# A change to a kernel

A Trainium2 kernel in raw Bass. Each change is traced through the code before it is run; then its result is given, and at the end why.

## The inputs

From the reference program:

~~~python
kernel_name = 'mk_gnn_resnorm_d2_gnn_r8_3ee653'
~~~

The reference program's inputs, by name, type and shape:

~~~text
x: float32 [6250, 64]
src: int32 [200000]
dst: int32 [200000]
edge_type_32: int32 [200000]
edge_weight: float32 [200000]
L0_gnn_weight: float32 [4, 64, 64]
L0_gnn_w_comp: float32 [32, 4]
L0_gnn_bias: float32 [64]
L1_gnn_W: float32 [64, 64]
L1_gnn_b: float32 [64]
~~~

## The kernel

This version passes the check below. Parts that the changes do not touch are left out, as marked.

~~~python
import concourse.bass as bass
from concourse import mybir
from contextlib import ExitStack
N = 6250
E = 200000
D = 64
R = 32
B = 4
P = 128
CH = 8
U = 3
WIN = 48
CHUNKS = -(-E // P)
ITERS = CHUNKS // (CH * U)
TAIL = CHUNKS - ITERS * CH * U
GROUPS = ITERS * U + 1
# ... lines 17 to 27 stand in the diff
assert 0 < TAIL <= CH and TILES == BATCH * BATCHES and GROUPS <= 2 * P
LAST = N - (TILES - 1) * P
def gnn_two_layers(nc, x, src, dst, etype, eweight, w0, w_comp, bias0, w1, bias1, out):
    f32 = mybir.dt.float32
    i32 = mybir.dt.int32
    ALU = mybir.AluOpType
    ACT = mybir.ActivationFunctionType
    AX = mybir.AxisListType
    table = nc.dram_tensor("x1_table", (TILES * P, D), f32, kind="Internal").ap()
    edge_arrays = (src, dst, etype, eweight)
    SRC, DST, TYPE, WEIGHT = range(4)
    ctx = ExitStack()
    with ctx:
        def sb(name, shape, dt=f32):
            return ctx.enter_context(nc.sbuf_tensor(name, shape, dt))
        def pb(name, shape):
            return ctx.enter_context(nc.psum_tensor(name, shape, f32))
        def sem(name):
            return ctx.enter_context(nc.semaphore(name))
        ident = sb("ident", [P, P])
        ones = sb("ones", [P, P])
        type_iota_sb = sb("type_iota_sb", [P, R])
        win_iota_sb = sb("win_iota_sb", [P, WIN])
        win_steps = sb("win_steps", [P, EXTRA])
# ... lines 52 to 57 stand in the diff
        max_span = sb("max_span", [P, 1])
        further = sb("further", [P, EXTRA])
        n_further = sb("n_further", [P, 1])
        n_passes = sb("n_passes", [1, 1], i32)
        edges = sb("edges", [P, 4, CHUNKS])
        local_dst = sb("local_dst", [P, CHUNKS])
# ... lines 64 to 95 stand in the diff
        dve_ps = pb("dve_ps", [P, 512])
        type_iota = dve_ps[:, 0:R]
        win_iota = dve_ps[:, R:R + WIN]
        hits = dve_ps[:, 128:128 + CH * WIN].rearrange("p (c w) -> p c w", c=CH)
        sums_ps = [pb(f"sums_ps{s}", [P, 512]) for s in range(U)]
        node_ps = pb("node_ps", [P, 512])
        x_loaded = sem("x_loaded")
        params_loaded = sem("params_loaded")
        dst_loaded = sem("dst_loaded")
        consts_ready = sem("consts_ready")
        pool_step = sem("pool_step")
        params_zeroed = sem("params_zeroed")
        diag_ready = sem("diag_ready")
        bases_spread = sem("bases_spread")
        passes_ready = sem("passes_ready")
        start_step = sem("start_step")
# ... lines 112 to 117 stand in the diff
        gathers_begun = sem("gathers_begun")
        rows_gathered = [sem(f"rows_gathered{s}") for s in range(U)]
        types_hot = sem("types_hot")
        types_turned = sem("types_turned")
        types_copied = sem("types_copied")
        coefs_ready = sem("coefs_ready")
        dst_local = sem("dst_local")
        hits_ready = sem("hits_ready")
        coefs_weighted = sem("coefs_weighted")
        factors_ready = sem("factors_ready")
        group_summed = sem("group_summed")
# ... lines 129 to 146 stand in the diff
        def chunks_of(g):
# ... lines 148 to 189 stand in the diff
            nc.gpsimd.memset(ident[:, :], 0.0).then_inc(pool_step, 1)
            pool.wait_ge(pool_step, 2)
            nc.gpsimd.affine_select(out=ident[:, :], in_=ident[:, :], compare_op=ALU.not_equal, fill=1.0, base=0,
                                    pattern=[[-1, P]], channel_multiplier=1).then_inc(consts_ready, 1)
            nc.gpsimd.iota(type_iota_sb[:, :], pattern=[[1, R]], base=0, channel_multiplier=0,
                           allow_small_or_imprecise_dtypes=True).then_inc(consts_ready, 1)
            nc.gpsimd.iota(win_iota_sb[:, :], pattern=[[1, WIN]], base=0, channel_multiplier=0,
                           allow_small_or_imprecise_dtypes=True).then_inc(consts_ready, 1)
# ... lines 198 to 208 stand in the diff
                pool.wait_ge(idx_ready, step + 1)
                pool.sem_inc(gathers_begun, 1)
                for j in range(chunks):
                    pool.indirect_dma_start(gathered_rows[:, s, j, 0:D], None, rows,
                                            bass.IndirectOffsetOnAxis(ap=idx[:, s, j:j + 1], axis=0)
                                            ).then_inc(rows_gathered[s], 16)
# ... lines 215 to 221 stand in the diff
                        for s in range(U):
                            gather_group(step0 + i * U + s, s, CH, rows)
# ... lines 224 to 241 stand in the diff
                act.wait_ge(group_summed, step + 1)
                nc.scalar.copy(idx[:, s, 0:chunks], edges[:, SRC, bass.ds(g * CH, chunks)]).then_inc(idx_ready, count)
                if layer == 0:
                    act.wait_ge(types_turned, step + 1)
                    for h in range(-(-chunks // 4)):
# ... lines 247 to 266 stand in the diff
            pe.wait_ge(consts_ready, 5)
            turned = 0
            for a in (SRC, DST, TYPE, WEIGHT):
                if a == WEIGHT:
                    pe.wait_ge(rows_loaded[a], 32)
# ... lines 272 to 293 stand in the diff
            def look_up_coefs(step, s, chunks, count):
                pe.wait_ge(types_hot, step + 1)
                for h in range(-(-chunks // 4)):
                    n = min(4, chunks - 4 * h)
                    last = nc.tensor.transpose(types_ps[0:n * R, h * P:h * P + P],
                                               type_hot[:, s, 4 * h:4 * h + n, :].rearrange("p c r -> p (c r)"),
                                               ident[:, :])
                last.then_inc(types_turned, count)
                pe.wait_ge(types_copied, step + 1)
                pe.wait_ge(coefs_weighted, step + 1)
                for h in range(-(-chunks // 4)):
                    n = min(4, chunks - 4 * h)
                    last = nc.tensor.matmul(coefs_ps[:, 4 * h * B:(4 * h + n) * B], type_hot_t[0:n * R, h, :],
                                            wc_blocks[0:n * R, 0:n * B], start=True, stop=True)
                last.then_inc(coefs_ready, count)
            def sum_group(layer, step, s, use, chunks, count):
                pe.wait_ge(rows_gathered[s], use)
                pe.wait_ge(factors_ready, step + 2)
# ... lines 312 to 320 stand in the diff
                last.then_inc(group_summed, count)
            for layer in range(2):
                with pe.Fori(0, passes) as k:
                    kk = k + passes if layer else k
                    step0 = kk * STEPS
                    use0 = [kk * PER_PASS[s] for s in range(U)]
                    def front(i, s, chunks, count):
                        if layer == 0:
                            look_up_coefs(step0 + i * U + s, s, chunks, count)
                    def back(i, s, chunks, count):
                        sum_group(layer, step0 + i * U + s, s, use0[s] + i * WHOLE + 16 * chunks, chunks, count)
                    front(0, 0, CH, 1)
                    front(0, 1, CH, 1)
                    front(0, 2, CH, 1)
                    back(0, 0, CH, 1)
                    with pe.Fori(1, ITERS) as i:
                        for s in range(U):
                            front(i, s, CH, 1)
                            if s < 2:
                                back(i - 1, s + 1, CH, 1)
                            else:
                                back(i, 0, CH, 1)
                    front(ITERS, 0, TAIL, U)
                    back(ITERS - 1, 1, CH, 1)
# ... lines 345 to 369 stand in the diff
                        if t % 4 == 3 or t == TILES - 1:
                            last.then_inc(x1_turned, 1)
        @block.vector
# ... lines 373 to 381 stand in the diff
            nc.vector.memset(lo[:, 1:2], 0.0).then_inc(start_step, 1)
            nc.vector.memset(hi[:, 1:2], 0.0).then_inc(start_step, 1)
            dve.wait_ge(start_step, 2)
            dve.wait_ge(dst_loaded, 48)
            for h in range(2):
                n = P if h == 0 else GROUPS - P
                nc.vector.tensor_reduce(lo[0:n, h:h + 1], dst_by_group[0:n, h, :], AX.X, ALU.min).then_inc(start_step, 1)
                nc.vector.tensor_reduce(hi[0:n, h:h + 1], dst_by_group[0:n, h, :], AX.X, ALU.max).then_inc(start_step, 1)
            dve.wait_ge(start_step, 6)
            nc.vector.tensor_tensor(span[:, :], hi[:, :], lo[:, :], ALU.subtract).then_inc(start_step, 1)
            dve.wait_ge(start_step, 7)
            dve.wait_ge(consts_ready, 5)
            for h in range(2):
                nc.vector.tensor_scalar(diag[:, h, :], ident[:, :], lo[:, h:h + 1], None, ALU.mult).then_inc(diag_ready, 1)
                nc.vector.tensor_scalar(diag[:, 2 + h, :], ident[:, :], span[:, h:h + 1], None, ALU.mult).then_inc(diag_ready, 1)
            nc.vector.tensor_copy(type_iota, type_iota_sb[:, :])
            nc.vector.tensor_copy(win_iota, win_iota_sb[:, :]).then_inc(start_step, 1)
            dve.wait_ge(bases_spread, 1)
            nc.vector.tensor_reduce(max_span[:, :], node_ps[:, 256:256 + GROUPS], AX.X, ALU.max).then_inc(start_step, 1)
            dve.wait_ge(start_step, 9)
            nc.vector.tensor_scalar(further[:, :], win_steps[:, :], max_span[:, 0:1], None, ALU.is_le).then_inc(start_step, 1)
            dve.wait_ge(start_step, 10)
            nc.vector.tensor_reduce(n_further[:, :], further[:, :], AX.X, ALU.add).then_inc(start_step, 1)
# ... lines 405 to 415 stand in the diff
                dve.wait_ge(group_summed, step + 1)
                cols = bass.ds(g * CH, chunks)
                if layer == 0:
                    nc.vector.tensor_tensor(type_hot[:, s, 0:chunks, :],
                                            edges[:, TYPE, cols].unsqueeze(2).to_broadcast([P, chunks, R]),
                                            type_iota.unsqueeze(1).to_broadcast([P, chunks, R]),
                                            ALU.is_equal).then_inc(types_hot, count)
                dve.wait_ge(factors_ready, step + 1)
                nc.vector.tensor_tensor(hits[:, 0:chunks, :], win_iota.unsqueeze(1).to_broadcast([P, chunks, WIN]),
                                        local_dst[:, cols].unsqueeze(2).to_broadcast([P, chunks, WIN]),
                                        ALU.is_equal).then_inc(hits_ready, count)
                if layer == 0:
                    dve.wait_ge(coefs_ready, step + 1)
                    nc.vector.tensor_tensor(coef_w[:, s, 0:chunks, :],
                                            coefs_ps[:, 0:chunks * B].rearrange("p (c b) -> p c b", b=B),
                                            edges[:, WEIGHT, cols].unsqueeze(2).to_broadcast([P, chunks, B]),
                                            ALU.mult).then_inc(coefs_weighted, count)
                    dve.wait_ge(coefs_weighted, step + 2)
                    dve.wait_ge(hits_ready, step + 1)
                    nc.vector.tensor_tensor(factors[:, s, 0:chunks, :, :],
                                            hits[:, 0:chunks, :].unsqueeze(2).to_broadcast([P, chunks, B, WIN]),
                                            coef_w[:, s, 0:chunks, :].unsqueeze(3).to_broadcast([P, chunks, B, WIN]),
                                            ALU.mult).then_inc(factors_ready, count)
                else:
                    dve.wait_ge(hits_ready, step + 1)
                    nc.vector.tensor_tensor(factors[:, s, 0:chunks, 0, :], hits[:, 0:chunks, :],
                                            edges[:, WEIGHT, cols].unsqueeze(2).to_broadcast([P, chunks, WIN]),
                                            ALU.mult).then_inc(factors_ready, count)
            def add_window(layer, step, g, s, count):
                node = dve.value_load(base_int[0:1, bass.ds(g, 1)], min_val=0, max_val=N)
# ... lines 446 to 458 stand in the diff
                nc.vector.tensor_tensor(local_dst[:, 0:whole].rearrange("p (g c) -> p g c", c=CH),
                                        edges[:, DST, 0:whole].rearrange("p (g c) -> p g c", c=CH),
                                        first_base[:, 0:GROUPS - 1].unsqueeze(2).to_broadcast([P, GROUPS - 1, CH]),
                                        ALU.subtract).then_inc(base_ready, 1)
# ... lines 463 to 468 stand in the diff
                    dve.wait_ge(base_ready, kk * 3 + 4 + 4 * layer)
                    def front(i, s, chunks, count):
                        weigh(layer, step0 + i * U + s, i * U + s, s, chunks, count)
                    def back(i, s, count):
                        add_window(layer, step0 + i * U + s, i * U + s, s, count)
# ... lines 474 to 481 stand in the diff
                            front(i, s, CH, 1)
                            if s < 2:
                                back(i - 1, s + 1, 1)
                            else:
                                back(i, 0, 1)
                    front(ITERS, 0, TAIL, U)
                    back(ITERS - 1, 1, 1)
                    back(ITERS - 1, 2, 1)
                    back(ITERS, 0, U)
                    dve.wait_ge(window_added, step0 + STEPS + FREE)
                    nc.vector.tensor_scalar(base[:, :], base[:, :], float(WIN), float(N), ALU.add, ALU.min).then_inc(base_ready, 1)
# ... lines 493 to 551 stand in the diff
    import numpy as _np
    import concourse.bacc as _bacc
    from concourse import mybir as _mybir
    from concourse.bass_utils import run_bass_kernel_spmd as _run
    nc = _bacc.Bacc("TRN2", target_bir_lowering=False, num_devices=1)
    arrays, args = {}, []
    for name in _INS:
        a = _np.ascontiguousarray(inputs[name])
        if name in _FILL:
            a = _np.concatenate([a, _np.full((CHUNKS * P - E,), _FILL[name], a.dtype)])
        arrays[f"in_{name}"] = a
        args.append(nc.dram_tensor(f"in_{name}", a.shape, _mybir.dt.from_np(a.dtype), kind="ExternalInput").ap())
    y = nc.dram_tensor("out_y", (N, D), _mybir.dt.float32, kind="ExternalOutput").ap()
# ... lines 565 to 567 left out
~~~

## The check

Each version is built for the chip and then run in the instruction-level simulator with its race detector on. The run must end, and the outputs must be finite and agree with the reference within bounds. A version can fail by a data race, a semaphore race, a deadlock, NaN or inf, wrong values, a read of memory that it has not written, or a refusal by the build. The simulator fills memory that was never written with NaN and refuses most reads of bytes that still belong to an earlier tile.

## Change 1, to the kernel above

~~~diff
--- before.py
+++ after.py
@@ -17,11 +17,14 @@
 BLOCKS = -(-CHUNKS // P)
 LEFT = CHUNKS - (BLOCKS - 1) * P
 TURN = 4
+TURNS = -(-BLOCKS // TURN)
 STEPS = (ITERS + 1) * U
 TILES = -(-N // P)
 NPAD = TILES * P + WIN
 BATCH = 7
 BATCHES = TILES // BATCH
+HALF = B // 2
+PARTS = [(0, 3), (3, BATCHES)]
 EXTRA = -(-N // WIN)
 EPS = 1e-5
 TINY = 1.1754943508222875e-38
@@ -52,6 +55,8 @@
         lo = sb("lo", [P, 2])
         hi = sb("hi", [P, 2])
         span = sb("span", [P, 2])
+        dst_by_group = sb("dst_by_group", [P, 2, P * CH], i32)
+        diag = sb("diag", [P, 4, P])
         first_base = sb("first_base", [P, GROUPS])
         base = sb("base", [1, GROUPS])
         base_int = sb("base_int", [1, GROUPS], i32)
@@ -64,32 +69,34 @@
         idx = sb("idx", [P, U, CH], i32)
         gathered_rows = sb("gathered_rows", [P, U, CH, D + 16])
         type_hot = sb("type_hot", [P, U, CH, R])
-        diag = type_hot[:, :, :, :].rearrange("p s c r -> p (s c r)")[:, 0:4 * P].rearrange("p (d q) -> p d q", d=4)
         type_hot_t = sb("type_hot_t", [P, 2, P])
         coef_w = sb("coef_w", [P, U, CH, B])
         factors = sb("factors", [P, U, CH, B, WIN])
-        dst_by_group = factors[:, :, :, :, :].rearrange("p s c b w -> p (s c b w)")[:, 0:2 * P * CH] \
-            .bitcast(i32).rearrange("p (h e) -> p h e", h=2)
         wc_blocks = sb("wc_blocks", [P, 4 * B])
-        w0_sb = sb("w0_sb", [D + 1, B, D])
-        w1_sb = sb("w1_sb", [D + 1, D + 1])
+        w0_sb = sb("w0_sb", [P, HALF, D])
+        w1_sb = sb("w1_sb", [D + 1, D])
+        deg_col = sb("deg_col", [D + 1, 1])
+        bias0_bc = sb("bias0_bc", [P, D])
+        neg_bias0 = sb("neg_bias0", [P, D])
         bias1_bc = sb("bias1_bc", [P, D])
         x_nodes = sb("x_nodes", [P, TILES, D])
         edge_rows = sb("edge_rows", [P, 4, BLOCKS, P])
         room = edge_rows[:, :, :, :].rearrange("p a t e -> p (a t e)")
         x1_nodes = room[:, 0:TILES * (D + 1)].rearrange("p (t f) -> p t f", f=D + 1)
-        y_nodes = room[:, TILES * (D + 1):TILES * (2 * D + 1)].rearrange("p (t f) -> p t f", f=D)
-        acc0 = sb("acc0", [D + 1, B, NPAD])
-        acc1 = acc0[:, 0, :]
-        h_nodes = sb("h_nodes", [P, BATCH, D])
-        stats = sb("stats", [P, BATCH, 6])
-        mean_var = sb("mean_var", [P, BATCH, 2])
-        var_eps = sb("var_eps", [P, BATCH])
-        std = sb("std", [P, BATCH])
-        rstd = sb("rstd", [P, BATCH])
-        has_deg = sb("has_deg", [P, BATCH])
-        safe_deg = sb("safe_deg", [P, BATCH])
-        inv_deg = sb("inv_deg", [P, BATCH])
+        h_nodes = room[:, TILES * (D + 1):TILES * (2 * D + 1)].rearrange("p (t f) -> p t f", f=D)
+        xb_nodes = sb("xb_nodes", [P, TILES, D])
+        acc0 = sb("acc0", [P, HALF, NPAD])
+        acc1 = acc0[0:D + 1, 0, :]
+        stats = sb("stats", [P, TILES, 6])
+        mean = sb("mean", [P, TILES])
+        half_diff = sb("half_diff", [P, TILES])
+        var_eps = sb("var_eps", [P, TILES])
+        std = sb("std", [P, TILES])
+        rstd = sb("rstd", [P, TILES])
+        newton = sb("newton", [P, TILES])
+        neg_mean_rstd = sb("neg_mean_rstd", [P, TILES])
+        has_deg = sb("has_deg", [P, TILES])
+        inv_deg = sb("inv_deg", [P, TILES])
         types_ps = pb("types_ps", [P, 512])
         coefs_ps = pb("coefs_ps", [P, 512])
         turn_ps = [types_ps, coefs_ps]
@@ -112,6 +119,8 @@
         base_ready = sem("base_ready")
         rows_loaded = [sem(f"rows_loaded{a}") for a in range(4)]
         rows_are_float = [sem(f"rows_are_float{a}") for a in range(3)]
+        sources_ready = sem("sources_ready")
+        acc_zeroed = sem("acc_zeroed")
         rows_turned = sem("rows_turned")
         edges_ready = sem("edges_ready")
         idx_ready = sem("idx_ready")
@@ -129,18 +138,24 @@
         window_added = sem("window_added")
         nodes_out = sem("nodes_out")
         nodes_read = sem("nodes_read")
+        nodes_added = sem("nodes_added")
+        degs_out = sem("degs_out")
+        deg_step = sem("deg_step")
+        stats_ready = sem("stats_ready")
         norm_step = sem("norm_step")
         var_ready = sem("var_ready")
         std_ready = sem("std_ready")
-        x1_ready = sem("x1_ready")
+        norm_ready = sem("norm_ready")
+        bias_ready = sem("bias_ready")
+        bias_added = sem("bias_added")
+        part_a_normed = sem("part_a_normed")
+        part_b_normed = sem("part_b_normed")
         x1_turned = sem("x1_turned")
         self_added = sem("self_added")
         x1_stored = sem("x1_stored")
-        y_ready = sem("y_ready")
         y_stored = sem("y_stored")
-        bias_added = sem("bias_added")
         block = ctx.enter_context(nc.Block())
-        N_PARAMS = 4 + 1 + 1 + 1 + 1
+        N_PARAMS = 4 + 2 + 1 + 2
         WHOLE = 16 * CH
         PER_PASS = [ITERS * WHOLE + (16 * TAIL if s == 0 else 0) for s in range(U)]
         FREE = U
@@ -148,42 +163,43 @@
             return TAIL if g == GROUPS - 1 else CH
         def weight_of(tail):
             return U if tail else 1
+        def load_rows(queue, a):
+            to = edge_rows[:, a, :, :] if a == WEIGHT else edge_rows[:, a, :, :].bitcast(i32)
+            rows = edge_arrays[a].rearrange("(c e) -> c e", e=P)
+            whole = (BLOCKS - 1) * P
+            queue.dma_start(to[:, 0:BLOCKS - 1, :], rows[0:whole, :].rearrange("(t p) e -> p t e", p=P)).then_inc(rows_loaded[a], 16)
+            queue.dma_start(to[0:LEFT, BLOCKS - 1, :], rows[whole:CHUNKS, :]).then_inc(rows_loaded[a], 16)
         @block.sync
         def _(sp):
-            def load_rows(a):
-                to = edge_rows[:, a, :, :] if a == WEIGHT else edge_rows[:, a, :, :].bitcast(i32)
-                rows = edge_arrays[a].rearrange("(c e) -> c e", e=P)
-                whole = (BLOCKS - 1) * P
-                sp.dma_start(to[:, 0:BLOCKS - 1, :], rows[0:whole, :].rearrange("(t p) e -> p t e", p=P)).then_inc(rows_loaded[a], 16)
-                sp.dma_start(to[0:LEFT, BLOCKS - 1, :], rows[whole:CHUNKS, :]).then_inc(rows_loaded[a], 16)
             sp.dma_start(dst_by_group[:, 0, :], dst[0:P * P * CH].rearrange("(g e) -> g e", g=P)).then_inc(dst_loaded, 16)
             rest = GROUPS - 1 - P
             sp.dma_start(dst_by_group[0:rest, 1, :],
                          dst[P * P * CH:(GROUPS - 1) * P * CH].rearrange("(g e) -> g e", g=rest)).then_inc(dst_loaded, 16)
             sp.dma_start(dst_by_group[rest:rest + 1, 1, :],
                          dst[(CHUNKS - CH) * P:CHUNKS * P].rearrange("(g e) -> g e", g=1)).then_inc(dst_loaded, 16)
-            for a in (SRC, DST, TYPE, WEIGHT):
-                load_rows(a)
+            for a in (DST, TYPE, WEIGHT):
+                load_rows(sp, a)
             sp.wait_ge(params_zeroed, 1)
             for j in range(4):
                 sp.dma_start(wc_blocks[R * j:R * j + R, B * j:B * j + B], w_comp[:, :]).then_inc(params_loaded, 16)
-            sp.dma_start(w0_sb[0:D, :, :], w0.rearrange("b i o -> i b o")).then_inc(params_loaded, 16)
-            sp.dma_start(w0_sb[D:D + 1, 0, :], bias0.rearrange("(a o) -> a o", a=1)).then_inc(params_loaded, 16)
-            sp.dma_start(w1_sb[0:D, 0:D], w1[:, :]).then_inc(params_loaded, 16)
+            for h in range(2):
+                sp.dma_start(w0_sb[D * h:D * h + D, :, :], w0[HALF * h:HALF * h + HALF].rearrange("b i o -> i b o")).then_inc(params_loaded, 16)
+            sp.dma_start(w1_sb[0:D, :], w1[:, :]).then_inc(params_loaded, 16)
+            sp.dma_start(bias0_bc[:, :], bias0.rearrange("(a o) -> a o", a=1).to_broadcast([P, D])).then_inc(params_loaded, 16)
             sp.dma_start(bias1_bc[:, :], bias1.rearrange("(a o) -> a o", a=1).to_broadcast([P, D])).then_inc(params_loaded, 16)
             sp.dma_start(x_nodes[:, 0:TILES - 1, :], x[0:(TILES - 1) * P, :].rearrange("(t p) f -> p t f", p=P)).then_inc(x_loaded, 16)
             sp.dma_start(x_nodes[0:LAST, TILES - 1, :], x[(TILES - 1) * P:N, :]).then_inc(x_loaded, 16)
-            for b in range(BATCHES):
-                sp.wait_ge(x1_ready, b + 1)
-                sp.dma_start(table[b * BATCH * P:(b + 1) * BATCH * P, :].rearrange("(t p) f -> p t f", p=P),
-                             x1_nodes[:, b * BATCH:(b + 1) * BATCH, 0:D]).then_inc(x1_stored, 16)
-            for b in range(BATCHES):
-                sp.wait_ge(y_ready, b + 1)
-                t0, t1 = b * BATCH, min((b + 1) * BATCH, TILES - 1)
+            for done, (b0, b1) in zip((part_a_normed, part_b_normed), PARTS):
+                sp.wait_ge(done, 1)
+                sp.dma_start(table[b0 * BATCH * P:b1 * BATCH * P, :].rearrange("(t p) f -> p t f", p=P),
+                             x1_nodes[:, b0 * BATCH:b1 * BATCH, 0:D]).then_inc(x1_stored, 16)
+            for done, (b0, b1) in zip((part_a_normed, part_b_normed), PARTS):
+                sp.wait_ge(done, 2)
+                t0, t1 = b0 * BATCH, min(b1 * BATCH, TILES - 1)
                 sp.dma_start(out[t0 * P:t1 * P, :].rearrange("(t p) f -> p t f", p=P),
-                             y_nodes[:, t0:t1, :]).then_inc(y_stored, 16)
-            sp.dma_start(out[(TILES - 1) * P:N, :], y_nodes[0:LAST, TILES - 1, :]).then_inc(y_stored, 16)
-            sp.wait_ge(y_stored, 16 * (BATCHES + 1))
+                             h_nodes[:, t0:t1, :]).then_inc(y_stored, 16)
+            sp.dma_start(out[(TILES - 1) * P:N, :], h_nodes[0:LAST, TILES - 1, :]).then_inc(y_stored, 16)
+            sp.wait_ge(y_stored, 16 * (len(PARTS) + 1))
         @block.gpsimd
         def _(pool):
             nc.gpsimd.memset(ones[:, :], 1.0).then_inc(pool_step, 1)
@@ -198,11 +214,7 @@
             nc.gpsimd.iota(win_steps[:, :], pattern=[[WIN, EXTRA]], base=WIN, channel_multiplier=0,
                            allow_small_or_imprecise_dtypes=True).then_inc(consts_ready, 1)
             nc.gpsimd.memset(gathered_rows[:, :, :, D:D + 1], 1.0).then_inc(consts_ready, 1)
-            for a in (DST, TYPE):
-                pool.wait_ge(rows_loaded[a], 32)
-                rows = edge_rows[:, a, :, :]
-                nc.gpsimd.tensor_copy(rows[:, 0:BLOCKS - 1, :], rows[:, 0:BLOCKS - 1, :].bitcast(i32)).then_inc(rows_are_float[a], 1)
-                nc.gpsimd.tensor_copy(rows[0:LEFT, BLOCKS - 1, :], rows[0:LEFT, BLOCKS - 1, :].bitcast(i32)).then_inc(rows_are_float[a], 1)
+            nc.gpsimd.memset(acc0[:, :, :], 0.0).then_inc(acc_zeroed, 1)
             pool.wait_ge(passes_ready, 1)
             passes = pool.value_load(n_passes[0:1, 0:1], min_val=1, max_val=EXTRA + 1)
             def gather_group(step, s, chunks, rows):
@@ -215,7 +227,7 @@
             for layer in range(2):
                 rows = table[:, :] if layer else x[:, :]
                 if layer:
-                    pool.wait_ge(x1_stored, 16 * BATCHES)
+                    pool.wait_ge(x1_stored, 16 * len(PARTS))
                 with pool.Fori(0, passes) as k:
                     step0 = (k + passes if layer else k) * STEPS
                     with pool.Fori(0, ITERS) as i:
@@ -224,18 +236,16 @@
                     gather_group(step0 + ITERS * U, 0, TAIL, rows)
         @block.scalar
         def _(act):
+            load_rows(act, SRC)
             act.wait_ge(rows_loaded[SRC], 32)
             rows = edge_rows[:, SRC, :, :]
             nc.scalar.copy(rows[:, 0:BLOCKS - 1, :], rows[:, 0:BLOCKS - 1, :].bitcast(i32)).then_inc(rows_are_float[SRC], 1)
             nc.scalar.copy(rows[0:LEFT, BLOCKS - 1, :], rows[0:LEFT, BLOCKS - 1, :].bitcast(i32)).then_inc(rows_are_float[SRC], 1)
-            turned = 0
-            for a in (SRC, DST, TYPE, WEIGHT):
-                for t in range(0, BLOCKS, TURN):
-                    n = min(TURN * P, CHUNKS - t * P)
-                    act.wait_ge(rows_turned, turned + 1)
-                    nc.scalar.copy(edges[:, a, t * P:t * P + n], turn_ps[turned % 2][:, 0:n]).then_inc(edges_ready, 1)
-                    turned += 1
-            act.wait_ge(edges_ready, turned)
+            for m, t in enumerate(range(0, BLOCKS, TURN)):
+                n = min(TURN * P, CHUNKS - t * P)
+                act.wait_ge(rows_turned, m + 1)
+                nc.scalar.copy(edges[:, SRC, t * P:t * P + n], turn_ps[m % 2][:, 0:n]).then_inc(sources_ready, 1)
+            act.wait_ge(sources_ready, TURNS)
             act.wait_ge(passes_ready, 1)
             passes = act.value_load(n_passes[0:1, 0:1], min_val=1, max_val=EXTRA + 1)
             def index_group(layer, step, g, s, chunks, count):
@@ -247,20 +257,27 @@
                         n = min(4, chunks - 4 * h) * R
                         last = nc.scalar.copy(type_hot_t[0:n, h, :], types_ps[0:n, h * P:h * P + P])
                     last.then_inc(types_copied, count)
+            def norm_part(layer, part):
+                b0, b1 = PARTS[part]
+                tiles = slice(b0 * BATCH, b1 * BATCH)
+                act.wait_ge(var_ready, 2 * layer + part + 1)
+                nc.scalar.activation(std[:, tiles], var_eps[:, tiles], ACT.Sqrt).then_inc(std_ready, 1)
+                if part == 0:
+                    act.wait_ge(norm_ready, 2 * layer + part + 1)
+                    to = h_nodes if layer else x1_nodes
+                    for t in range(b0 * BATCH, b1 * BATCH):
+                        last = nc.scalar.activation(to[:, t, 0:D], h_nodes[:, t, :], ACT.Identity,
+                                                    scale=rstd[:, t:t + 1], bias=neg_mean_rstd[:, t:t + 1])
+                    last.then_inc(part_a_normed, 1)
             for layer in range(2):
-                if layer:
-                    for b in range(BATCHES):
-                        act.wait_ge(var_ready, b + 1)
-                        nc.scalar.activation(std[:, :], var_eps[:, :], ACT.Sqrt).then_inc(std_ready, 1)
                 with act.Fori(0, passes) as k:
                     step0 = (k + passes if layer else k) * STEPS
                     with act.Fori(0, ITERS) as i:
                         for s in range(U):
                             index_group(layer, step0 + i * U + s, i * U + s, s, CH, 1)
                     index_group(layer, step0 + ITERS * U, ITERS * U, 0, TAIL, U)
-            for b in range(BATCHES):
-                act.wait_ge(var_ready, BATCHES + b + 1)
-                nc.scalar.activation(std[:, :], var_eps[:, :], ACT.Sqrt).then_inc(std_ready, 1)
+                for part in range(len(PARTS)):
+                    norm_part(layer, part)
         @block.tensor
         def _(pe):
             pe.sem_inc(group_summed, FREE)
@@ -272,22 +289,26 @@
                 else:
                     pe.wait_ge(rows_are_float[a], 2)
                 for t0 in range(0, BLOCKS, TURN):
-                    if turned >= 2:
-                        pe.wait_ge(edges_ready, turned - 1)
+                    if a == SRC and turned >= 2:
+                        pe.wait_ge(sources_ready, turned - 1)
+                    elif turned > TURNS + 1:
+                        pe.wait_ge(edges_ready, turned - TURNS - 1)
                     for t in range(t0, min(t0 + TURN, BLOCKS)):
                         n = min(P, CHUNKS - t * P)
                         last = nc.tensor.transpose(turn_ps[turned % 2][:, (t - t0) * P:(t - t0) * P + n],
                                                    edge_rows[0:n, a, t, :], ident[0:n, 0:n])
                     last.then_inc(rows_turned, 1)
                     turned += 1
-            pe.wait_ge(edges_ready, turned)
-            pe.wait_ge(diag_ready, 4)
-            for h in range(2):
-                n = P if h == 0 else GROUPS - P
-                nc.tensor.matmul(node_ps[:, P * h:P * h + n], ones[:, :], diag[:, h, 0:n], start=True, stop=True)
-                last = nc.tensor.matmul(node_ps[:, 256 + P * h:256 + P * h + n], ones[:, :], diag[:, 2 + h, 0:n],
-                                        start=True, stop=True)
-            last.then_inc(bases_spread, 1)
+                if a == SRC:
+                    pe.wait_ge(diag_ready, 4)
+                    for h in range(2):
+                        n = P if h == 0 else GROUPS - P
+                        nc.tensor.matmul(node_ps[:, P * h:P * h + n], ones[:, :], diag[:, h, 0:n], start=True, stop=True)
+                        last = nc.tensor.matmul(node_ps[:, 256 + P * h:256 + P * h + n], ones[:, :], diag[:, 2 + h, 0:n],
+                                                start=True, stop=True)
+                    last.then_inc(bases_spread, 1)
+                    pe.wait_ge(sources_ready, TURNS)
+            pe.wait_ge(edges_ready, 3 * TURNS)
             pe.wait_ge(params_loaded, 16 * N_PARAMS)
             pe.wait_ge(passes_ready, 1)
             passes = pe.value_load(n_passes[0:1, 0:1], min_val=1, max_val=EXTRA + 1)
@@ -312,9 +333,10 @@
                 pe.wait_ge(window_added, step + 1)
                 for j in range(chunks):
                     if layer == 0:
-                        last = nc.tensor.matmul(sums_ps[s][0:D, 0:B * WIN], gathered_rows[:, s, j, 0:D],
-                                                factors[:, s, j, :, :].rearrange("p b w -> p (b w)"),
-                                                start=(j == 0), stop=(j == chunks - 1))
+                        for h in range(2):
+                            last = nc.tensor.matmul(sums_ps[s][D * h:D * h + D, 0:HALF * WIN], gathered_rows[:, s, j, 0:D],
+                                                    factors[:, s, j, HALF * h:HALF * h + HALF, :].rearrange("p b w -> p (b w)"),
+                                                    start=(j == 0), stop=(j == chunks - 1))
                     else:
                         last = nc.tensor.matmul(sums_ps[s][0:D + 1, 0:WIN], gathered_rows[:, s, j, 0:D + 1],
                                                 factors[:, s, j, 0, :], start=(j == 0), stop=(j == chunks - 1))
@@ -345,25 +367,29 @@
                     back(ITERS - 1, 2, CH, 1)
                     back(ITERS, 0, TAIL, U)
                 pe.wait_ge(window_added, (passes * 2 if layer else passes) * STEPS + FREE)
+                if layer:
+                    for t in range(TILES):
+                        last = nc.tensor.matmul(node_ps[:, t:t + 1], acc1[:, t * P:(t + 1) * P], deg_col[:, :], start=True, stop=True)
+                    last.then_inc(degs_out, 1)
                 for b in range(BATCHES):
-                    bank = sums_ps[b % 2]
-                    if b >= 2 or layer:
-                        pe.wait_ge(nodes_read, BATCHES * layer + b - 1)
+                    bank = sums_ps[b % U]
+                    if b >= U:
+                        pe.wait_ge(nodes_read, BATCHES * layer + b - U + 1)
                     for t in range(BATCH):
                         cols = slice((b * BATCH + t) * P, (b * BATCH + t + 1) * P)
+                        to = bank[:, t * D:(t + 1) * D]
                         if layer == 0:
-                            for c in range(B):
-                                kd = D + 1 if c == 0 else D
-                                last = nc.tensor.matmul(bank[:, t * D:(t + 1) * D], acc0[0:kd, c, cols],
-                                                        w0_sb[0:kd, c, :], start=(c == 0), stop=(c == B - 1))
+                            for c in range(HALF):
+                                last = nc.tensor.matmul(to, acc0[:, c, cols], w0_sb[:, c, :], start=(c == 0), stop=(c == HALF - 1))
                         else:
-                            last = nc.tensor.matmul(bank[:, t * (D + 1):(t + 1) * (D + 1)], acc1[:, cols], w1_sb[:, :],
-                                                    start=True, stop=True)
+                            last = nc.tensor.matmul(to, acc1[0:D, cols], w1_sb[0:D, :], start=True, stop=True)
                     last.then_inc(nodes_out, 1)
                 if layer == 0:
                     for t in range(TILES):
-                        if t % BATCH == 0:
-                            pe.wait_ge(x1_ready, t // BATCH + 1)
+                        if t == 0:
+                            pe.wait_ge(part_a_normed, 1)
+                        if t == PARTS[1][0] * BATCH:
+                            pe.wait_ge(part_b_normed, 1)
                         if t % 4 == 0 and t >= 4:
                             pe.wait_ge(self_added, t // 4)
                         last = nc.tensor.transpose(node_ps[0:D + 1, (t % 4) * P:(t % 4 + 1) * P], x1_nodes[:, t, :], ident[:, :])
@@ -373,9 +399,8 @@
         def _(dve):
             nc.vector.memset(x_nodes[:, TILES - 1, :], 0.0)
             nc.vector.memset(wc_blocks[:, :], 0.0)
-            nc.vector.memset(w1_sb[0:D, D:D + 1], 0.0)
-            nc.vector.memset(w1_sb[D:D + 1, 0:D], 0.0)
-            nc.vector.memset(w1_sb[D:D + 1, D:D + 1], 1.0).then_inc(params_zeroed, 1)
+            nc.vector.memset(deg_col[0:D, :], 0.0)
+            nc.vector.memset(deg_col[D:D + 1, :], 1.0).then_inc(params_zeroed, 1)
             dve.sem_inc(window_added, FREE)
             dve.sem_inc(coefs_weighted, 1)
             dve.sem_inc(factors_ready, 1)
@@ -405,11 +430,25 @@
             dve.wait_ge(start_step, 11)
             nc.vector.tensor_scalar(n_passes[0:1, :], n_further[0:1, :], 1.0, None, ALU.add).then_inc(passes_ready, 1)
             nc.vector.tensor_copy(first_base[:, :], node_ps[:, 0:GROUPS]).then_inc(start_step, 1)
-            nc.vector.memset(acc0[0:D, :, :], 0.0)
-            nc.vector.memset(acc0[D:D + 1, 0, :], 1.0)
-            dve.wait_ge(edges_ready, 4 * -(-BLOCKS // TURN))
-            nc.vector.memset(x1_nodes[:, :, D:D + 1], 1.0).then_inc(start_step, 1)
-            dve.wait_ge(start_step, 13)
+            for a in (DST, TYPE):
+                dve.wait_ge(rows_loaded[a], 32)
+                rows = edge_rows[:, a, :, :]
+                nc.vector.tensor_copy(rows[:, 0:BLOCKS - 1, :], rows[:, 0:BLOCKS - 1, :].bitcast(i32)).then_inc(rows_are_float[a], 1)
+                nc.vector.tensor_copy(rows[0:LEFT, BLOCKS - 1, :], rows[0:LEFT, BLOCKS - 1, :].bitcast(i32)).then_inc(rows_are_float[a], 1)
+            turned = TURNS
+            for a in (DST, TYPE, WEIGHT):
+                for t in range(0, BLOCKS, TURN):
+                    n = min(TURN * P, CHUNKS - t * P)
+                    dve.wait_ge(rows_turned, turned + 1)
+                    nc.vector.tensor_copy(edges[:, a, t * P:t * P + n], turn_ps[turned % 2][:, 0:n]).then_inc(edges_ready, 1)
+                    turned += 1
+            nc.vector.memset(x1_nodes[:, :, D:D + 1], 1.0)
+            dve.wait_ge(params_loaded, 16 * N_PARAMS)
+            nc.vector.tensor_scalar(neg_bias0[:, :], bias0_bc[:, :], -1.0, None, ALU.mult).then_inc(bias_ready, 1)
+            dve.wait_ge(edges_ready, 3 * TURNS)
+            dve.wait_ge(bias_ready, 1)
+            dve.wait_ge(start_step, 12)
+            dve.wait_ge(acc_zeroed, 1)
             dve.wait_ge(passes_ready, 1)
             passes = dve.value_load(n_passes[0:1, 0:1], min_val=1, max_val=EXTRA + 1)
             def weigh(layer, step, g, s, chunks, count):
@@ -446,13 +485,13 @@
                 dve.wait_ge(group_summed, step + 1 + FREE)
                 dve.wait_ge(window_added, step + FREE)
                 if layer == 0:
-                    nc.vector.tensor_tensor(acc0[0:D, :, bass.ds(node, WIN)], acc0[0:D, :, bass.ds(node, WIN)],
-                                            sums_ps[s][0:D, 0:B * WIN].rearrange("p (b w) -> p b w", b=B),
+                    nc.vector.tensor_tensor(acc0[:, :, bass.ds(node, WIN)], acc0[:, :, bass.ds(node, WIN)],
+                                            sums_ps[s][:, 0:HALF * WIN].rearrange("p (b w) -> p b w", b=HALF),
                                             ALU.add).then_inc(window_added, count)
                 else:
                     nc.vector.tensor_tensor(acc1[:, bass.ds(node, WIN)], acc1[:, bass.ds(node, WIN)],
                                             sums_ps[s][0:D + 1, 0:WIN], ALU.add).then_inc(window_added, count)
-            for layer in range(2):
+            def first_windows():
                 whole = (GROUPS - 1) * CH
                 nc.vector.tensor_copy(base[:, :], first_base[0:1, :]).then_inc(base_ready, 1)
                 nc.vector.tensor_copy(base_int[:, :], first_base[0:1, :]).then_inc(base_ready, 1)
@@ -463,6 +502,38 @@
                 nc.vector.tensor_tensor(local_dst[:, whole:CHUNKS], edges[:, DST, whole:CHUNKS],
                                         first_base[:, GROUPS - 1:GROUPS].to_broadcast([P, TAIL]),
                                         ALU.subtract).then_inc(base_ready, 1)
+            def norm_part(layer, part):
+                b0, b1 = PARTS[part]
+                ts = slice(b0 * BATCH, b1 * BATCH)
+                done = 10 * (2 * layer + part)
+                dve.wait_ge(stats_ready, BATCHES * layer + b1)
+                def step(instruction, n, wait=True):
+                    instruction.then_inc(norm_step, 1)
+                    if wait:
+                        dve.wait_ge(norm_step, done + n)
+                step(nc.vector.tensor_tensor(half_diff[:, ts], stats[:, ts, 1], stats[:, ts, 4], ALU.subtract), 1, False)
+                step(nc.vector.tensor_tensor(var_eps[:, ts], stats[:, ts, 2], stats[:, ts, 5], ALU.add), 2, False)
+                step(nc.vector.tensor_tensor(mean[:, ts], stats[:, ts, 1], stats[:, ts, 4], ALU.add), 3)
+                step(nc.vector.scalar_tensor_tensor(half_diff[:, ts], half_diff[:, ts], 0.25, half_diff[:, ts], ALU.mult, ALU.mult), 4, False)
+                step(nc.vector.tensor_scalar(var_eps[:, ts], var_eps[:, ts], 1.0 / D, EPS, ALU.mult, ALU.add), 5, False)
+                step(nc.vector.tensor_scalar(mean[:, ts], mean[:, ts], 0.5, None, ALU.mult), 6)
+                nc.vector.tensor_tensor(var_eps[:, ts], var_eps[:, ts], half_diff[:, ts], ALU.add).then_inc(var_ready, 1)
+                dve.wait_ge(std_ready, 2 * layer + part + 1)
+                step(nc.vector.reciprocal(rstd[:, ts], std[:, ts]), 7)
+                step(nc.vector.tensor_tensor(newton[:, ts], rstd[:, ts], rstd[:, ts], ALU.mult), 8)
+                step(nc.vector.scalar_tensor_tensor(newton[:, ts], newton[:, ts], -0.5, var_eps[:, ts], ALU.mult, ALU.mult), 9)
+                step(nc.vector.scalar_tensor_tensor(rstd[:, ts], newton[:, ts], 1.5, rstd[:, ts], ALU.add, ALU.mult), 10)
+                if part == 0:
+                    nc.vector.scalar_tensor_tensor(neg_mean_rstd[:, ts], mean[:, ts], -1.0, rstd[:, ts],
+                                                   ALU.mult, ALU.mult).then_inc(norm_ready, 1)
+                else:
+                    to = h_nodes if layer else x1_nodes
+                    for t in range(b0 * BATCH, b1 * BATCH):
+                        last = nc.vector.tensor_scalar(to[:, t, 0:D], h_nodes[:, t, :], mean[:, t:t + 1],
+                                                       rstd[:, t:t + 1], ALU.subtract, ALU.mult)
+                    last.then_inc(part_b_normed, 1)
+            first_windows()
+            for layer in range(2):
                 with dve.Fori(0, passes) as k:
                     kk = k + passes if layer else k
                     step0 = kk * STEPS
@@ -474,8 +545,11 @@
                     front(0, 0, CH, 1)
                     front(0, 1, CH, 1)
                     front(0, 2, CH, 1)
-                    if layer:
-                        dve.wait_ge(self_added, -(-TILES // 4))
+                    if layer == 0:
+                        dve.wait_ge(x_loaded, 32)
+                    from_nodes, bias = (x1_nodes, bias1_bc) if layer else (x_nodes, bias0_bc)
+                    nc.vector.tensor_tensor(xb_nodes[:, :, :], from_nodes[:, :, 0:D],
+                                            bias[:, :].unsqueeze(1).to_broadcast([P, TILES, D]), ALU.add).then_inc(bias_added, 1)
                     back(0, 0, 1)
                     with dve.Fori(1, ITERS) as i:
                         for s in range(U):
@@ -493,59 +567,51 @@
                     nc.vector.tensor_scalar(local_dst[:, :], local_dst[:, :], float(WIN), None, ALU.subtract).then_inc(base_ready, 1)
                     dve.wait_ge(base_ready, kk * 3 + 6 + 4 * layer)
                     nc.vector.tensor_copy(base_int[:, :], base[:, :]).then_inc(base_ready, 1)
-                if layer == 0:
-                    dve.wait_ge(x_loaded, 32)
+                dve.wait_ge(bias_added, passes * 2 if layer else passes)
+                if layer:
+                    dve.wait_ge(degs_out, 1)
+                    nc.vector.tensor_scalar(has_deg[:, :], node_ps[:, 0:TILES], 0.0, None, ALU.is_gt).then_inc(deg_step, 1)
+                    nc.vector.tensor_scalar(inv_deg[:, :], node_ps[:, 0:TILES], TINY, None, ALU.max).then_inc(deg_step, 1)
+                    dve.wait_ge(deg_step, 2)
+                    nc.vector.reciprocal(inv_deg[:, :], inv_deg[:, :]).then_inc(deg_step, 1)
+                    dve.wait_ge(deg_step, 3)
+                    nc.vector.tensor_tensor(inv_deg[:, :], inv_deg[:, :], has_deg[:, :], ALU.mult).then_inc(deg_step, 1)
+                    dve.wait_ge(deg_step, 4)
+                else:
+                    first_windows()
                 for b in range(BATCHES):
-                    turns = BATCHES * layer + b
-                    dve.wait_ge(nodes_out, turns + 1)
-                    bank = sums_ps[b % 2]
+                    batch = BATCHES * layer + b
                     tiles = slice(b * BATCH, (b + 1) * BATCH)
-                    done = 3 * BATCHES + 7 * b if layer else 3 * b
+                    rows = sums_ps[b % U][:, 0:BATCH * D].rearrange("p (t f) -> p t f", t=BATCH)
+                    dve.wait_ge(nodes_out, batch + 1)
                     if layer == 0:
-                        nc.vector.scalar_tensor_tensor(h_nodes[:, :, :], bank[:, 0:BATCH * D].rearrange("p (t f) -> p t f", t=BATCH),
-                                                       0.0, x_nodes[:, tiles, :], ALU.max, ALU.add).then_inc(nodes_read, 1)
+                        nc.vector.tensor_tensor(h_nodes[:, tiles, :], rows, neg_bias0[:, :].unsqueeze(1).to_broadcast([P, BATCH, D]),
+                                                ALU.max).then_inc(nodes_read, 1)
+                        dve.wait_ge(nodes_read, batch + 1)
+                        nc.vector.tensor_tensor(h_nodes[:, tiles, :], h_nodes[:, tiles, :], xb_nodes[:, tiles, :], ALU.add).then_inc(nodes_added, 1)
                     else:
-                        rows = bank[:, 0:BATCH * (D + 1)].rearrange("p (t f) -> p t f", t=BATCH)
-                        nc.vector.tensor_scalar(has_deg[:, :], rows[:, :, D], 0.0, None, ALU.is_gt).then_inc(norm_step, 1)
-                        nc.vector.tensor_scalar(safe_deg[:, :], rows[:, :, D], TINY, None, ALU.max).then_inc(norm_step, 1)
-                        dve.wait_ge(norm_step, done + 2)
-                        nc.vector.reciprocal(inv_deg[:, :], safe_deg[:, :]).then_inc(norm_step, 1)
-                        dve.wait_ge(norm_step, done + 3)
-                        nc.vector.tensor_tensor(inv_deg[:, :], inv_deg[:, :], has_deg[:, :], ALU.mult).then_inc(norm_step, 1)
-                        dve.wait_ge(norm_step, done + 4)
-                        done += 4
                         for t in range(BATCH):
-                            last = nc.vector.scalar_tensor_tensor(h_nodes[:, t, :], rows[:, t, 0:D], inv_deg[:, t:t + 1],
-                                                                  x_nodes[:, b * BATCH + t, :], ALU.mult, ALU.add)
-                        last.then_inc(nodes_read, 1)
-                    dve.wait_ge(nodes_read, turns + 1)
-                    for t in range(BATCH):
+                            last = nc.vector.scalar_tensor_tensor(h_nodes[:, b * BATCH + t, :], rows[:, t, :],
+                                                                  inv_deg[:, b * BATCH + t:b * BATCH + t + 1],
+                                                                  xb_nodes[:, b * BATCH + t, :], ALU.mult, ALU.add)
+                            if t == BATCH - 1:
+                                last.then_inc(nodes_read, 1)
+                    dve.wait_ge(nodes_read, batch + 1)
+                    dve.wait_ge(nodes_added, min(batch + 1, BATCHES))
+                    for t in range(b * BATCH, (b + 1) * BATCH):
                         last = nc.vector.bn_stats(stats[:, t, :], h_nodes[:, t, :])
-                    last.then_inc(norm_step, 1)
-                    dve.wait_ge(norm_step, done + 1)
-                    for t in range(BATCH):
-                        last = nc.vector.bn_aggr(mean_var[:, t, :], stats[:, t, :])
-                    last.then_inc(norm_step, 1)
-                    dve.wait_ge(norm_step, done + 2)
-                    nc.vector.tensor_scalar(var_eps[:, :], mean_var[:, :, 1], EPS, None, ALU.add).then_inc(var_ready, 1)
-                    dve.wait_ge(std_ready, turns + 1)
-                    nc.vector.reciprocal(rstd[:, :], std[:, :]).then_inc(norm_step, 1)
-                    dve.wait_ge(norm_step, done + 3)
-                    to = x1_nodes if layer == 0 else y_nodes
-                    for t in range(BATCH):
-                        last = nc.vector.tensor_scalar(to[:, b * BATCH + t, 0:D], h_nodes[:, t, :], mean_var[:, t, 0:1],
-                                                       rstd[:, t:t + 1], ALU.subtract, ALU.mult)
-                    last.then_inc(x1_ready if layer == 0 else y_ready, 1)
-                    dve.wait_ge(x1_ready if layer == 0 else y_ready, b + 1)
+                    last.then_inc(stats_ready, 1)
+                    if b + 1 == PARTS[0][1]:
+                        norm_part(layer, 0)
+                norm_part(layer, 1)
                 if layer == 0:
                     for q in range(-(-TILES // 4)):
                         n = min(4, TILES - 4 * q) * P
                         dve.wait_ge(x1_turned, q + 1)
                         nc.vector.tensor_copy(acc1[:, q * 4 * P:q * 4 * P + n], node_ps[0:D + 1, 0:n]).then_inc(self_added, 1)
-                    dve.wait_ge(params_loaded, 16 * N_PARAMS)
-                    nc.vector.tensor_tensor(x_nodes[:, :, :], x1_nodes[:, :, 0:D],
-                                            bias1_bc[:, :].unsqueeze(1).to_broadcast([P, TILES, D]), ALU.add).then_inc(bias_added, 1)
-                    dve.wait_ge(bias_added, 1)
+                    dve.wait_ge(self_added, -(-TILES // 4))
+                    dve.wait_ge(part_a_normed, 1)
+                    dve.wait_ge(part_b_normed, 1)
 _INS = ['x', 'src', 'dst', 'edge_type_32', 'edge_weight', 'L0_gnn_weight', 'L0_gnn_w_comp', 'L0_gnn_bias', 'L1_gnn_W', 'L1_gnn_b']
 _FILL = {'src': 0, 'dst': N - 1, 'edge_type_32': 0, 'edge_weight': 0}
 def kernel(**inputs):
~~~

### Trace

1. Hunks in order.
- Constants: `TURNS`, `HALF = B // 2`, `PARTS = [(0, 3), (3, BATCHES)]`.
- Buffers: `dst_by_group` and `diag` get their own storage. `w0_sb`/`acc0` become 128-partition, HALF-deep tensors, and `acc1` is `acc0[0:D + 1, 0, :]`. `h_nodes` moves into `room`. New: `xb_nodes`, `deg_col`, `bias0_bc`, `neg_bias0`, and norm columns of width TILES.
- Semaphores: `sources_ready`, `acc_zeroed`, `nodes_added`, `degs_out`, `deg_step`, `stats_ready`, `norm_ready`, `bias_ready`, `part_a_normed`, `part_b_normed`; `N_PARAMS` changes.
- SP: loads, two table stores, three output stores. Pool: zeroes `acc0`, drops the casts. ACT: SRC load and turns, `norm_part`. PE: reordered turns, split layer-0 sums, degree matmuls, banks `b % U`. DVE: casts, turns, `first_windows`, `norm_part`, bias sums, degrees.

2. Numbers: CHUNKS 1563, ITERS 65, TAIL 3, GROUPS 196, BLOCKS 13, LEFT 27, TURNS 4, TILES 49, NPAD 6320, BATCHES 7. Space per partition: `acc0` is 2*6320*4 = 50560 B where it was 101120 B. New storage is 8192 + 2048 + 12544 B plus small columns, so the total shrinks. `room` holds 4*13*128 = 6656 elements and `h_nodes` ends at 49*129 = 6321, inside it.

3. Can a turn overwrite a bank still being read? PE turns 0 to 3 are SRC. Turn 2 waits `sources_ready` 1 (copy of turn 0), turn 3 waits 2. After SRC, `pe.wait_ge(sources_ready, TURNS)` drains both banks. Turns 4 and 5 need no wait. Turn 6 waits `edges_ready` 6-4-1 = 1, which is the DVE copy of turn 4. Turn 15 waits 10, the copy of turn 13. Safe.

4. Does the startup close into a cycle? PE waits `diag_ready` 4 after SRC. DVE gives it without needing any later PE step, then waits `bases_spread`, which PE sends before DST. DVE then casts DST and TYPE, giving `rows_are_float` 2 each. Its own wait on `rows_turned` 5 follows those casts. `start_step` reaches 12 with the `first_base` copy: 2, 6, 7, 8, 9, 10, 11, 12. The chain moves.

5. Parameters: 4 `wc_blocks` + 2 `w0_sb` + 1 `w1_sb` + 2 bias DMAs = 9, and `N_PARAMS` is 9. `deg_col` rows 0:64 are 0 and row 64 is 1, both before `params_zeroed`. The `x1_nodes` ones column is written after `rows_turned` 16, so PE has read all of `edge_rows`.

6. Split sums: h = 0 writes partitions 0:64, h = 1 writes 64:128, each with `start=(j == 0)` in one bank. Can the second start clear the first group's bits? The Trainium skill's PSUM page says a start clears the bank only for the 32-partition quadrants that the matmul writes. These are quadrants 0-1 and 2-3, so the groups are independent. `w0_sb[D*h + i, c]` is weight HALF*h + c, matching the `factors` slice and the `acc0` layout. `acc_zeroed` is awaited by DVE before the first window add.

7. Layer-0 values: `max(rows, -bias0) + (x + bias0)` equals relu(rows + bias0) + x. `bias_added` gets one increment per pass, so the waits `passes` and `passes * 2` fit. `xb_nodes` in layer 1 reads `x1_nodes` after `part_a_normed` 1 and `part_b_normed` 1.

8. Batches: banks rotate over three. b = 3 waits `nodes_read` 7*layer + 1, b = 6 waits 7*layer + 4; each batch gives one. Banks for b < 3 are released by the final `window_added` wait. The degree columns go to `node_ps`, whose last DVE read precedes layer 1's window adds. Seven tiles fill 448 columns of 512.

9. `first_windows()` in layer 0's end rewrites `base` directly after `tensor_copy(base_int, base)` without a wait on `base_ready`. Is that an unordered pair? Both run on VectorE, a strict FIFO, and the hazard is a write after a read of the same ascending columns (and a rewrite of `base_int`). The page on VectorE reports stale reads only for read-after-write. It does not prove this pair safe for every checker, so a small doubt stays. The count is right: 4 per call and 3 per pass agree with `kk * 3 + 4 + 4 * layer`.

10. `norm_part` on DVE: `norm_step` gets 10 increments per part, and `done = 10 * (2 * layer + part)` fits. `var_ready` gets one per part, so it takes values 1, 2, 3, 4, matching ACT's `2 * layer + part + 1`. `std_ready` is given for every part too, and its waits use the same formula.

11. Does `norm_ready` follow the same count? Its only increment is DVE's `neg_mean_rstd` instruction, under `if part == 0`. Calls with part 0 happen once in layer 0 and once in layer 1. The values reached are therefore 1 and then 2. ACT waits `act.wait_ge(norm_ready, 2 * layer + part + 1)`, also under `if part == 0`.
- Layer 0, part 0: needs 1, gets 1.
- Layer 1, part 0: needs 3, and the maximum is 2.
The semaphore is introduced by this diff, so its increments are all in changed lines and none other appears. `FREE`-style presets exist only for `window_added`, `group_summed`, `coefs_weighted` and `factors_ready`.

12. Following the stall: ACT does the layer-1 part-0 Sqrt (`std_ready` 3), so DVE finishes part 0 and makes `norm_ready` 2. ACT then stands at 3. `part_a_normed` stays 1, so SP stays at `sp.wait_ge(done, 2)` for part A. ACT never reaches part 1, so `std_ready` never becomes 4. DVE gives `var_ready` 4 and then waits `std_ready` 4 for ever. No engine can supply the missing increment.

13. Remaining places: the layer-0 table store waits `part_a_normed` 1 and `part_b_normed` 1, and Pool waits `x1_stored` 32 for two DMAs. PE transposes wait part B at t = 21. In layer 1, DVE waits `nodes_added` min(b + 8, 7) = 7, already reached. `deg_step` goes 2, 3, 4 in order. These close.

14. Weighing: the `norm_ready` shortfall is independent of schedule and data, and stops ACT, DVE and SP in layer 1. The only competing doubt is step 9's same-engine rewrite, which FIFO order makes unlikely to be reported. The forecast is a hang at the layer-1 part-0 normalisation.

Verdict before the run: it deadlocks (chance of passing: 2 in 100).

### Result

The version failed with a data race.

~~~text
RaceCondition: Single-core race (core 0)
WRITE(base) without proper synchronization with prior op READ(base) which is DVE instruction #1028, but this WRITE is only synchronized with DVE instructions through #1027.
Prior Instruction I-1728 : DVE TensorCopy wait:S[base_ready]>=R[DVE_tmp_1725] out=[dt.int32@base_int_set:[[196, 1], [1, 196]]] in=[dt.float32@base_set:[[196, 1], [1, 196]]]  update:S[base_ready]++1
Current Instruction I-1732 : DVE TensorCopy wait:S[bias_added]>=R[DVE_tmp_load_n_passes_1397] out=[dt.float32@base_set:[[196, 1], [1, 196]]] in=[dt.float32@first_base_set:[[196, 1], [1, 196]]]  update:S[base_ready]++1
~~~

## Trying a fix

The message names a WRITE of `base` (I-1732, the first copy in `first_windows()`) against the READ of `base` by DVE #1028 (I-1728, the last `base_int` copy of a pass), while DVE is synchronized only through #1027. Step 9 named this pair and thought it harmless. The change moved `first_windows()` directly behind the pass loop, where only `bias_added` is awaited, and its increment comes earlier in the pass. `base_ready` is 4 after the first call and gains 3 per pass, so the repair must await `passes * 3 + 4` before the rewrite; this also covers `base_int`. The first call needs no such wait. Separately, step 11's count holds: `norm_ready` rises once per layer, so ACT must await `layer + 1`.

~~~diff
--- before.py
+++ after.py
@@ -264,5 +264,5 @@
                 nc.scalar.activation(std[:, tiles], var_eps[:, tiles], ACT.Sqrt).then_inc(std_ready, 1)
                 if part == 0:
-                    act.wait_ge(norm_ready, 2 * layer + part + 1)
+                    act.wait_ge(norm_ready, layer + 1)
                     to = h_nodes if layer else x1_nodes
                     for t in range(b0 * BATCH, b1 * BATCH):
@@ -579,4 +579,5 @@
                     dve.wait_ge(deg_step, 4)
                 else:
+                    dve.wait_ge(base_ready, passes * 3 + 4)
                     first_windows()
                 for b in range(BATCHES):
~~~

After the loop `base_ready` stands at exactly `passes * 3 + 4`, so the wait ends and orders both the read of `base` and the write of `base_int` before the rewrite. The four later increments follow it on DVE, and layer 1 still finds `passes * 3 + 8`. `norm_ready` now needs 1 and then 2, both supplied. The remaining risk is a fault in the layer-1 code or the normalisation that the early stop hid; the printed counts there close. Chance of passing: 83 in 100.

The patched version passed the check.

The pass shows that the wait on `passes * 3 + 4` clears the reported pair and that no other fault stops the run; the patched version was not run on a chip. The patch cures the fault and keeps every part of the change. It gives up only a possible overlap of the last `base_int` copy with the rewrite on DVE. The `norm_ready` hunk was not tested alone, so the hang that it removes rests on the count. No further printed place needs mending.

## Why change 1 failed

The rule comes from the message: on VectorE, as here, a compute instruction that rewrites what an earlier one read needs a wait or an explicit drain that covers the reader's completion. Before the change, the rewrite stood at the head of layer 1. The batch loop's waits on later DVE increments, such as `norm_step` and `x1_ready`, came first and covered the copy.

Of the data hazards between two instructions, the Trainium skill's VectorE page measures only the stale read-after-write. Whether a chip would be harmed by this write-after-read is therefore unclear.

The second rule is that a semaphore raised only for part 0 must be awaited by the number of such calls, one per layer, and not by the number of parts.

The trace in hindsight. Step 9 found the exact pair, then let it go: "Both run on VectorE, a strict FIFO". It took issue order as sufficient, although it admitted that this did not prove the pair safe "for every checker". The printed code itself waits between such pairs: `dve.wait_ge(base_ready, kk * 3 + 4 + 4 * layer)` at the head of a pass covers the previous pass's `base_int` copy before this pass rewrites `base`. Asking which increment orders the rewrite would have shown only `bias_added`, given earlier in the pass. Step 9 also said "without a wait on `base_ready`" but never named the waits that had stood there before the move.

Step 14 then ranked this below the hang, though the race is met at the end of layer 0 and the hang only in layer 1. The arithmetic of steps 11 and 12 holds: `norm_ready` reaches 2 and ACT waits for 3. No run reached that hang. The patched version does not have it, since it waits `layer + 1`.

To carry over. When a change moves a block that rewrites a buffer to an earlier place on the same engine, list the waits it no longer follows, and find one whose increment comes from the buffer's last reader or, where that is a compute instruction, from a later compute instruction of its engine. FIFO order alone did not satisfy this race detector.
